# A change to a kernel

A Trainium2 kernel in raw Bass. Each change is traced through the code before it is run; then its result is given, and at the end why.

## The kernel

This version passes the check below. Parts that the changes do not touch are left out, as marked.

~~~python
from contextlib import ExitStack
import numpy as np
import concourse.bass as bass
from concourse import mybir
F32 = mybir.dt.float32
F32R = mybir.dt.float32r
I32 = mybir.dt.int32
ALU = mybir.AluOpType
ACT = mybir.ActivationFunctionType
AX_X = mybir.AxisListType.X
P = 128
QUAD = 4
RSQRT_SEED = float(0x5F3759DF)
MASKED = -1.0e37
START = 1
def rope_tables(n, dim, window):
    half = np.arange(0, dim, 2, dtype=np.float32)
# ... lines 18 to 34 left out
def adaln_ffn_program(nc, x, cond, wqT, bq, wk, bk, wvT, bv, woT, bo,
                      wqkv, q_scale, k_scale, wo, ln_g, ln_b, w1, b1, w2, b2, out):
    B, N, D = x.shape
    L, _, QKV = wqkv.shape
    HD = q_scale.shape[1]
    INNER = QKV // 3
    H = INNER // HD
    HID = w2.shape[1]
    CH = 16
    CHD = D // CH
    KT_ = D // P
    PAIRS = INNER // P
    TB = N // P
    TILES = B * TB
    BLOCKS = TILES // QUAD
    BPB = TB // QUAD
    HM = -(-HID // P)
    ROWS = [min(P, HID - m * P) for m in range(HM)]
    WIN = 3
    SLOTS = QUAD + WIN - 1
# ... lines 55 to 61 stand in the diff
    rope_dram = nc.inline_tensor(np.ascontiguousarray(rope).reshape(P, TB * 4 * HD), "rope_const").ap()
    mask_dram = nc.inline_tensor(band_masks().reshape(P, 3 * WIN * P), "mask_const").ap()
    head_of = (np.arange(D).reshape(KT_, P).T[:, :, None] // CHD == np.arange(CH)[None, None, :])
    headmask_dram = nc.inline_tensor(
        np.ascontiguousarray((head_of / np.sqrt(CHD)).astype(np.float32)).reshape(P, KT_ * CH), "headmask_const").ap()
    x_in = nc.dram_tensor("x_layer_in", (SROWS, D), F32).ap()
    x_mid = nc.dram_tensor("x_after_attention", (SROWS, D), F32).ap()
    x_rows = x.rearrange("b n d -> (b n) d")
    out_rows = out.rearrange("b n d -> (b n) d")
    ctx = ExitStack()
    sems = []
    def sem(name):
        sems.append(ctx.enter_context(nc.semaphore(name)))
        return sems[-1]
    def sb_in(stack):
        return lambda name, shape, dt=F32: stack.enter_context(nc.sbuf_tensor(name, shape, dt))
    def pair(sb, name, shape):
        return sb(name + "_hi", shape, F32R), sb(name + "_lo", shape, F32R)
    with ctx:
        sb = sb_in(ctx)
        ident = sb("ident", [P, P])
        f_last_cell = sb("f_last_cell", [P, 1])
        out_tiles = sb("out_tiles", [P, 2, D])
        bank = [ctx.enter_context(nc.psum_tensor(f"bank{i}", [P, 512], F32)) for i in range(2)]
        pt_banks = ctx.enter_context(nc.psum_tensor("bank23", [P, 2, 512], F32))
        bank += [pt_banks[:, 0, :], pt_banks[:, 1, :]]
        bank += [ctx.enter_context(nc.psum_tensor(f"bank{i}", [P, 512], F32)) for i in range(4, 8)]
        with ExitStack() as st:
            s = sb_in(st)
            c_wv = pair(s, "c_wv", [P, KT_, 2, CW])
            c_wo = pair(s, "c_wo", [P, KT_, D])
            c_wq = s("c_wq", [P, KT_, D])
            c_wk = s("c_wk", [P, KT_, D])
            c_wv_raw = s("c_wv_raw", [P, KT_, D])
# ... lines 96 to 101 left out
            c_bv = s("c_bv", [P, D])
            c_bo = s("c_bo", [P, D])
            c_qT = s("c_qT", [P, KT_, B])
            c_qblk = s("c_qblk", [P, KT_, B, CH])
            c_A = s("c_A", [P, KT_, B * CH])
            c_c = s("c_c", [P, B * CH])
            c_x = s("c_x", [P, QUAD, D])
            zero = s("zero", [P, D])
            c_xT = pair(s, "c_xT", [P, 2, KT_, P])
            c_att = s("c_att", [P, 2, CH])
            c_tmp = s("c_tmp", [P, 2, D])
            c_ctx = s("c_ctx", [P, 2, D])
            c_ctxT = pair(s, "c_ctxT", [P, 2, KT_, P])
# ... lines 115 to 145 left out
        with ExitStack() as st:
# ... lines 147 to 158 left out
            f_w1 = pair(s, "f_w1", [P, KT_, 2 * HID])
            f_w2 = pair(s, "f_w2", [P, HM, D])
            f_hraw = s("f_hraw", [P, 2, QUAD * P])
            f_hT = pair(s, "f_hT", [P, 2, KT_, QUAD * P])
            f_gate = s("f_gate", [P, 2, QUAD * P])
            f_uraw = s("f_uraw", [P, 2, QUAD * P])
            f_u = pair(s, "f_u", [P, 2, QUAD * P])
        waits_over = {eng.engine: sem(f"waits_over{i}") for i, eng in enumerate((nc.sync, nc.tensor, nc.vector, nc.gpsimd))}
        ident_in = sem("ident_in"); zero_set = sem("zero_set"); pads_out = sem("pads_out")
        c_q_in = sem("c_q_in"); c_bk_in = sem("c_bk_in"); c_bias_in = sem("c_bias_in"); c_wq_in = sem("c_wq_in"); c_wk_in = sem("c_wk_in")
        c_wv_in = sem("c_wv_in"); c_wo_in = sem("c_wo_in"); c_x_in = [sem(f"c_x_in{i}") for i in range(QUAD)]
        c_bk_set = sem("c_bk_set"); c_q_mm = sem("c_q_mm"); c_q_set = sem("c_q_set"); c_A_mm = sem("c_A_mm")
        c_A_set = sem("c_A_set"); c_wvo_hi = sem("c_wvo_hi"); c_wvo_lo = sem("c_wvo_lo"); c_Ab_hi = sem("c_Ab_hi")
        c_Ab_lo = sem("c_Ab_lo"); c_xT_mm = sem("c_xT_mm"); c_xT_hi = sem("c_xT_hi"); c_xT_lo = sem("c_xT_lo")
        c_v_mm = sem("c_v_mm"); c_att_add = sem("c_att_add"); c_att_set = sem("c_att_set"); c_v_biased = sem("c_v_biased")
        c_ctx_set = sem("c_ctx_set"); c_ctxT_mm = sem("c_ctxT_mm"); c_ctxT_hi = sem("c_ctxT_hi")
        c_ctxT_lo = sem("c_ctxT_lo"); c_o_mm = sem("c_o_mm"); c_o_set = sem("c_o_set")
        c_stored = [sem(f"c_stored{i}") for i in range(2)]
# ... lines 177 to 212 left out
        def row_of_tile(x):
            return x * P + x // TB
        def here(x):
            return 0 <= x < TILES
        def load_shifted(sp, src, dst, row, done):
            sp.dma_start(dst[:, 0:HALF], src[bass.ds(row + 1, P), 0:HALF]).then_inc(done, 16)
            sp.dma_start(dst[:, HALF:D], src[bass.ds(row, P), HALF:D]).then_inc(done, 16)
        def load_shifted_block(eng, src, dst, row, done):
            for half, first in ((slice(0, HALF), row + 1), (slice(HALF, D), row)):
                eng.dma_start(dst[:, :, half], src[bass.ds(first, QUAD * P), half].rearrange("(j p) d -> p j d", p=P))\
                   .then_inc(done, 16)
        def stage_up(eng, l, m):
            for side in range(2):
                c0 = side * HID + m * P
                eng.dma_start(f_stage1[:, m % 2, side, :, 0:ROWS[m]],
                              w1[bass.ds(l, 1), :, c0:c0 + ROWS[m]].rearrange("a (k p) n -> p (a k) n", p=P))\
                   .then_inc(f_stage1_in[m % 2], 16)
        def stage_down(eng, l, m):
            eng.dma_start(f_stage2[0:ROWS[m], m % 2, :],
                          w2[bass.ds(l, 1), m * P:m * P + ROWS[m], :].rearrange("a p n -> (a p) n"))\
# ... lines 233 to 235 left out
        assert HM == 11 and BLOCKS % 2 == 0
        def pair_of(u, what):
            return 4 + 2 * ((SLOT[what] + u * len(SLOT)) % 2)
        def waits_end(eng):
            eng.sem_inc(waits_over[eng.engine], 1)
        def three_passes(pe, dst, w, m, start, stop):
            pe.matmul(dst, w[0], m[0], start=start, stop=False)
            pe.matmul(dst, w[0], m[1], start=False, stop=False)
            return pe.matmul(dst, w[1], m[0], start=False, stop=stop)
        ctx.enter_context(nc.allow_non_contiguous_dma(reason="small vectors laid along the partitions"))
        block = ctx.enter_context(nc.Block())
# ... lines 247 to 252 stand in the diff
                        sp.dma_start(c_cond[:], cond).then_inc(c_q_in, 16)
                sp.dma_start(ident[:], ident_dram).then_inc(ident_in, 16)
                sp.dma_start(c_x[:, 0, :], x_rows[0:P, :]).then_inc(c_x_in[0], 16)
                sp.dma_start(c_bq[:], bq.rearrange("(k p) -> p k", p=P)).then_inc(c_q_in, 16)
                sp.dma_start(c_headmask[:], headmask_dram.rearrange("p (k h) -> p k h", k=KT_)).then_inc(c_q_in, 16)
                sp.dma_start(c_wv_raw[:], wvT.rearrange("(k p) n -> p k n", p=P)).then_inc(c_wv_in, 16)
                for r in range(1, QUAD):
                    sp.dma_start(c_x[:, r, :], x_rows[r * P:(r + 1) * P, :]).then_inc(c_x_in[r], 16)
                sp.dma_start(c_bv[:], bv.unsqueeze(0).to_broadcast([P, D])).then_inc(c_bias_in, 16)
                sp.dma_start(c_bo[:], bo.unsqueeze(0).to_broadcast([P, D])).then_inc(c_bias_in, 16)
                sp.wait_ge(zero_set, START + 1)
                for scratch in (x_in, x_mid):
                    for b in range(B):
                        sp.dma_start(scratch[b * BROWS:b * BROWS + 1, :], zero[0:1, :]).then_inc(pads_out, 16)
# ... lines 267 to 287 stand in the diff
                    sp.wait_ge(f_stored[i], START + l * (BLOCKS * 32))
                    waits_end(sp)
                sp.wait_ge(f_hT_lo, START + l * FHTS)
                sp.wait_ge(f_hT_hi, START + l * FHTS)
                waits_end(sp)
                def load_h(x):
                    if x >= QUAD:
                        sp.wait_ge(a_hT_mm, START + l * TILES + x - QUAD + 1)
                    load_shifted(sp, x_in, a_h[:, x % QUAD, :], row_of_tile(x), a_h_in[x % QUAD])
                def load_res(x):
                    if x >= 2:
                        sp.wait_ge(a_out_set, START + l * TILES + x - 1)
                    sp.dma_start(a_res[:, x % 2, :], x_in[row_of_tile(x) + 1:row_of_tile(x) + 1 + P, :])\
                      .then_inc(a_res_in[x % 2], 16)
                def store(x):
                    sp.wait_ge(a_out_set, START + l * TILES + x + 1)
                    sp.dma_start(x_mid[row_of_tile(x) + 1:row_of_tile(x) + 1 + P, :], out_tiles[:, x % 2, :])\
                      .then_inc(a_stored[x % 2], 16)
                def carry(blk):
                    g = l * TILES + (blk + 1) * QUAD
# ... lines 308 to 355 left out
            def feed(l):
# ... lines 357 to 369 left out
                for m in range(HM):
# ... lines 371 to 378 left out
                    if m == 0:
                        for side in range(2):
                            c0 = side * HID
# ... lines 382 to 387 left out
                        sp.dma_start(f_b2[:], b2[bass.ds(l, 1), :].to_broadcast([P, D])).then_inc(f_small_in, 16)
                for blk in range(0, BLOCKS):
# ... lines 390 to 398 left out
                    for j in range(QUAD):
                        sp.wait_ge(f_out_set, START + n * QUAD + j + 1)
                        sp.dma_start(x_in[bass.ds(row_of(blk, j) + 1, P), :], f_res[:, j, :]).then_inc(f_stored[j], 16)
                        sp.dma_start(out_rows[bass.ds((blk * QUAD + j) * P, P), :], f_res[:, j, :])\
# ... lines 403 to 407 left out
            for i in range(QUAD):
                sp.wait_ge(f_stored[i], START + L * (BLOCKS * 32))
            sp.wait_ge(f_h_in, START + L * (BLOCKS + 1) * 32)
        @block.tensor
        def _(pe):
            def transpose_tile(dst, src):
                for k in range(KT_):
                    mm = pe.transpose(dst[:, k * P:(k + 1) * P], src[:, k * P:(k + 1) * P], ident[:])
                return mm
            def condition():
                pe.wait_ge(c_q_in, START + 3 * 16)
                pe.wait_ge(c_wq_in, START + KT_ * 16)
                for m in range(KT_):
                    for k in range(KT_):
                        mm = pe.matmul(bank[6][:, m * B:(m + 1) * B], c_wq[:, k, m * P:(m + 1) * P], c_cond[:, k, :],
                                       start=(k == 0), stop=(k == KT_ - 1))
# ... lines 424 to 430 stand in the diff
                    for m in range(KT_):
                        mm = pe.matmul(bank[1][:, k * B * CH:(k + 1) * B * CH], c_wk[:, m, k * P:(k + 1) * P],
                                       c_qblk[:, m, :, :].rearrange("p b h -> p (b h)"),
                                       start=(m == 0), stop=(m == KT_ - 1))
                pe.wait_ge(c_bk_set, START + 1)
                for m in range(KT_):
                    mm = pe.matmul(bank[2][:, 0:B * CH], c_bk_wide[:, m, :],
# ... lines 438 to 506 stand in the diff
                def h_T(x):
                    pe.wait_ge(a_h_in[x % QUAD], START + (l * BLOCKS + x // QUAD + 1) * 32)
                    if x == 1:
# ... lines 510 to 524 left out
                def project(which, x, done):
# ... lines 526 to 528 left out
                    for k in range(KT_):
                        mm = three_passes(pe, work[:], [a_hT[i][:, x % 2, k, :] for i in range(2)],
                                          [a_w[which][i][:, k, :] for i in range(2)], k == 0, k == KT_ - 1)
                    mm.then_inc(done, 1)
# ... lines 533 to 548 left out
                def project_out(x):
# ... lines 550 to 558 left out
                    for k in range(PAIRS):
                        mm = three_passes(pe, work[:], [a_OT[i][:, k, :] for i in range(2)],
# ... lines 561 to 577 left out
                def p_T(x, i):
                    pe.wait_ge(a_P_set, START + (G + x) * H + 2 * i + 2)
                    pe.wait_ge(a_PT_lo, START + (G + x) * PAIRS + i)
                    for odd in range(2):
                        for kb in range(WIN):
                            mm = pe.transpose(pt_banks[:, odd, kb * P:(kb + 1) * P],
                                              a_P[:, (2 * i + odd) % 4, kb * P:(kb + 1) * P], ident[:])
                    mm.then_inc(a_PT_mm, 1)
                def pv(x, i):
# ... lines 587 to 592 left out
                    for odd in range(2):
                        h = 2 * i + odd
                        for kb in range(WIN):
                            mm = three_passes(pe, bank[4 + odd][0:HD, i * P:(i + 1) * P],
# ... lines 597 to 634 left out
            def feed(l):
                def h_T(k, dst):
                    for j in range(QUAD):
                        mm = pe.transpose(dst[:, j * P:(j + 1) * P], f_h[:, j, k * P:(k + 1) * P], ident[:])
# ... lines 639 to 642 left out
                def one_block(blk, u):
                    n = l * BLOCKS + blk
                    nh = l * FHTS + (blk + 1) * KT_
                    def up(m):
# ... lines 647 to 653 left out
                        for which, dst, done in ((0, pair_of(u, m), f_a_mm), (1, pair_of(u, m) + 1, f_g_mm)):
                            pe.wait_ge(f_w1_hi, START + l * HM + m + 1)
                            pe.wait_ge(f_w1_lo, START + l * HM + m + 1)
                            c0 = which * HID + m * P
                            for k in range(KT_):
                                mm = three_passes(pe, bank[dst][0:ROWS[m], :],
# ... lines 660 to 662 left out
                    def next_h_T(k):
                        if k == 0:
                            pe.wait_ge(f_h_normed, START + (l * (BLOCKS + 1) + blk + 2) * QUAD)
# ... lines 666 to 670 left out
                    def down(m):
# ... lines 672 to 675 left out
                        for j in range(QUAD):
                            if m == 0:
                                pe.wait_ge(f_out_set, START + n * QUAD)
                            mm = three_passes(pe, bank[j][:],
                                              [f_u[i][0:ROWS[m], m % 2, j * P:(j + 1) * P] for i in range(2)],
                                              [f_w2[i][0:ROWS[m], m, :] for i in range(2)], m == 0, m == HM - 1)
                        mm.then_inc(f_w2_mm, 1)
# ... lines 683 to 692 left out
                for two in range(0, BLOCKS // 2):
# ... lines 694 to 699 left out
        @block.scalar
        def _(act):
            def condition():
                act.dma_start(c_wk[:], wk.rearrange("(k p) n -> p k n", p=P)).then_inc(c_wk_in, 16)
# ... lines 704 to 749 stand in the diff
                turn, work = bank[6], bank[7]
                def square(which, x):
                    act.wait_ge((a_q_mm, a_k_mm)[which], START + G + x + 1)
                    act.wait_ge(a_ss_set, START + 2 * (G + x))
                    act.activation(a_sq[:, which, :], work[:], ACT.Square).then_inc((a_q_squared, a_k_squared)[which], 1)
                def q_copy(x):
                    act.wait_ge(a_q_rotated, START + G + x)
                    act.activation(a_qraw[:], work[:], ACT.Copy).then_inc(a_q_copied, 1)
                def k_copy(x):
                    act.wait_ge(a_k_rotated, START + G + x)
                    act.activation(a_kraw[:], work[:], ACT.Copy).then_inc(a_k_copied, 1)
                def h_T(x):
                    act.wait_ge(a_hT_mm, START + G + x + 1)
                    act.activation(a_hT[0][:, x % 2, :, :], quarters(turn[:]), ACT.Copy).then_inc(a_hT_hi, 1)
                def q_T(x):
                    act.wait_ge(a_QT_mm, START + G + x + 1)
                    act.activation(a_QT[0][:, x % 2, :, :], quarters(turn[:]), ACT.Copy).then_inc(a_QT_hi, 1)
                def k_T(x):
                    slot = x % QUAD + WIN - 1
                    act.wait_ge(a_KT_mm, START + G + x + 1)
                    act.activation(a_KT[0][:, :, slot * P:(slot + 1) * P], quarters(turn[:]), ACT.Copy).then_inc(a_KT_hi, 1)
                def value(x):
                    act.wait_ge(a_v_mm, START + G + x + 1)
                    act.activation(a_V[0][:, x % QUAD + WIN - 1, :], work[:], ACT.Copy).then_inc(a_V_hi, 1)
# ... lines 774 to 841 left out
            def feed(l):
# ... lines 843 to 851 left out
                for i in range(2):
                    act.wait_ge(a_stored[i], START + (l + 1) * (TILES // 2 * 16))
                for k in range(KT_):
                    act.wait_ge(f_hT_raw, START + l * FHTS + k + 1)
                    act.activation(f_hT[0][:, 0, k, :], f_hraw[:, k % 2, :], ACT.Copy).then_inc(f_hT_hi, 1)
                def one_block(blk, u):
                    n = l * BLOCKS + blk
                    act.wait_ge(f_hT_mm, START + l * FHTS + blk * KT_ + KT_)
                    load_shifted_block(act, x_mid, f_h, row_of(blk + 1, 0), f_h_in)
                    def h_T(k):
                        act.wait_ge(f_hT_raw, START + l * FHTS + (blk + 1) * KT_ + k + 1)
                        if k == 0:
                            act.wait_ge(f_g_mm, START + n * HM)
                        act.activation(f_hT[0][:, 1 - u, k, :], f_hraw[:, k % 2, :], ACT.Copy).then_inc(f_hT_hi, 1)
                    for m in range(HM):
                        act.wait_ge(f_g_mm, START + n * HM + m + 1)
                        act.wait_ge(f_u_raw, START + (n * HM + m - 1 if m >= 2 else n * HM))
                        act.activation(f_gate[0:ROWS[m], m % 2, :], bank[pair_of(u, m) + 1][0:ROWS[m], :], ACT.Gelu,
# ... lines 870 to 872 left out
                        act.activation(f_u[0][0:ROWS[m], m % 2, :], f_uraw[0:ROWS[m], m % 2, :], ACT.Copy)\
# ... lines 874 to 880 left out
                for two in range(0, BLOCKS // 2):
# ... lines 882 to 886 left out
                feed(l)
        @block.vector
        def _(dve):
            def condition():
                dve.memset(zero[:], 0.0).then_inc(zero_set, 1)
                dve.memset(f_last_cell[:], -1.0).then_inc(f_last_set, 1)
                dve.wait_ge(c_q_in, START + 3 * 16)
                dve.wait_ge(c_q_mm, START + 1)
                dve.tensor_tensor(c_qT[:], bank[6][:, 0:KT_ * B].rearrange("p (k b) -> p k b", k=KT_),
                                  c_bq[:].unsqueeze(2).to_broadcast([P, KT_, B]), ALU.add).then_inc(c_q_set, 1)
                dve.wait_ge(c_q_set, START + 1)
                dve.tensor_tensor(c_qblk[:], c_headmask[:].unsqueeze(2).to_broadcast([P, KT_, B, CH]),
                                  c_qT[:].unsqueeze(3).to_broadcast([P, KT_, B, CH]), ALU.mult).then_inc(c_q_set, 1)
# ... lines 900 to 981 stand in the diff
                turn, work = bank[6], bank[7]
                def sums(which, x):
                    dve.wait_ge((a_q_squared, a_k_squared)[which], START + G + x + 1)
                    dve.wait_ge(a_norms_set, START + G + x)
                    dve.tensor_reduce(a_ss[:, which * H:(which + 1) * H], a_sq[:, which, :].rearrange("p (h d) -> p h d", d=HD),
                                      AX_X, ALU.add).then_inc(a_ss_set, 1)
                def k_norm(x):
# ... lines 989 to 991 left out
                    dve.tensor_tensor(heads, heads, a_rs[:, H:2 * H].unsqueeze(2).to_broadcast([P, H, HD]), ALU.mult)\
                       .then_inc(a_k_normed, 1)
                def h_T(x):
                    dve.wait_ge(a_hT_hi, START + G + x + 1)
                    dve.tensor_tensor(a_hT[1][:, x % 2, :, :], quarters(turn[:]), a_hT[0][:, x % 2, :, :], ALU.subtract)\
                       .then_inc(a_hT_lo, 1)
                def q_T(x):
                    dve.wait_ge(a_QT_hi, START + G + x + 1)
                    dve.tensor_tensor(a_QT[1][:, x % 2, :, :], quarters(turn[:]), a_QT[0][:, x % 2, :, :], ALU.subtract).then_inc(a_QT_lo, 1)
                def k_T(x):
                    slot = x % QUAD + WIN - 1
                    dve.wait_ge(a_KT_hi, START + G + x + 1)
                    dve.tensor_tensor(a_KT[1][:, :, slot * P:(slot + 1) * P], quarters(turn[:]),
                                      a_KT[0][:, :, slot * P:(slot + 1) * P], ALU.subtract).then_inc(a_KT_lo, 1)
                def value(x):
                    slot = x % QUAD + WIN - 1
                    dve.wait_ge(a_V_hi, START + G + x + 1)
                    dve.tensor_tensor(a_V[1][:, slot, :], work[:], a_V[0][:, slot, :], ALU.subtract).then_inc(a_V_lo, 1)
# ... lines 1010 to 1196 left out
        def _(pool):
            def attention(l):
# ... lines 1199 to 1234 left out
                def rotate_k(x):
# ... lines 1236 to 1242 left out
                    pool.tensor_tensor(a_krot[:], a_krot[:], a_tmp[:], ALU.add).then_inc(a_k_rotated, 1)
# ... lines 1244 to 1257 left out
            def feed(l):
                for m in range(HM):
# ... lines 1260 to 1267 left out
                    for side in range(2):
                        lo = pool.tensor_tensor(wide(1)[:, side], raw[:, side], wide(0)[:, side], ALU.subtract)
                        if side == 0:
                            lo.then_inc(f_w1_hi, 1)
                        else:
                            lo.then_inc(f_w1_lo, 1)
# ... lines 1274 to 1276 left out
                        pool.tensor_copy(f_w2[0][0:ROWS[m], m, :], f_stage2[0:ROWS[m], m % 2, :]).then_inc(f_w2_hi, 1)
                    pool.wait_ge(f_w2_hi, START + l * HM + m + 1)
                    pool.tensor_tensor(f_w2[1][0:ROWS[m], m, :], f_stage2[0:ROWS[m], m % 2, :], f_w2[0][0:ROWS[m], m, :],
                                       ALU.subtract).then_inc(f_w2_lo, 1)
            for s in sems:
                pool.sem_inc(s, START)
            for l in range(0, L):
                attention(l)
                feed(l)
_INS = ["x", "cond_1024", "L0_cond_Wq", "L0_cond_bq", "L0_cond_Wk", "L0_cond_bk", "L0_cond_Wv", "L0_cond_bv",
        "L0_cond_Wo", "L0_cond_bo", "L0_ffn_wqkv", "L0_ffn_q_scale", "L0_ffn_k_scale", "L0_ffn_wo", "L0_ffn_ln_g",
        "L0_ffn_ln_b", "L0_ffn_w1", "L0_ffn_b1", "L0_ffn_w2", "L0_ffn_b2"]
# ... lines 1289 to 1306 left out
~~~

## The check

Each version is built for the chip and then run in the instruction-level simulator with its race detector on. The run must end, and the outputs must be finite and agree with the reference within bounds. A version can fail by a data race, a semaphore race, a deadlock, NaN or inf, wrong values, a read of memory that it has not written, or a refusal by the build. The simulator fills memory that was never written with NaN and refuses most reads of bytes that still belong to an earlier tile.

## Change 1, to the kernel above

~~~diff
--- before.py
+++ after.py
@@ -55,7 +55,8 @@
     HALF = D // 2
     BROWS = N + 1
     SROWS = B * BROWS + QUAD * P + 1
-    CW = HALF + CH // 2
+    CA = CH // 2
+    CW = CA + HALF + CA
     assert HD * 2 == P and D == 4 * P and INNER == 4 * P and TB % QUAD == 0 and CHD * CH == D
     ident_dram = nc.inline_tensor(np.eye(P, dtype=np.float32), "identity_const").ap()
     rope = rope_tables(N, HD, 256).reshape(TB, P, 4, HD).transpose(1, 0, 2, 3)
@@ -247,6 +248,10 @@
         @block.sync
         def _(sp):
             def condition():
+                def store(t):
+                    sp.wait_ge(c_o_set, START + t + 1)
+                    sp.dma_start(x_in[row_of_tile(t) + 1:row_of_tile(t) + 1 + P, :], out_tiles[:, t % 2, :])\
+                      .then_inc(c_stored[t % 2], 16)
                 for k in range(KT_):
                     sp.dma_start(c_wq[:, k, :], wqT[k * P:(k + 1) * P, :]).then_inc(c_wq_in, 16)
                     if k == 0:
@@ -267,21 +272,17 @@
                     for r in range(QUAD):
                         sp.dma_start(scratch[B * BROWS + r * P:B * BROWS + (r + 1) * P, :], zero[:]).then_inc(pads_out, 16)
                     sp.dma_start(scratch[SROWS - 1:SROWS, :], zero[0:1, :]).then_inc(pads_out, 16)
-                for b in range(B):
-                    for blk in range(0, BPB):
-                        tile0 = (b * BPB + blk) * QUAD
-                        for j in range(QUAD):
-                            sp.wait_ge(c_o_set, START + tile0 + j + 1)
-                            sp.dma_start(x_in[bass.ds(b * BROWS + 1 + (blk * QUAD + j) * P, P), :],
-                                         out_tiles[:, j % 2, :]).then_inc(c_stored[j % 2], 16)
-                            nxt = (b * BPB + blk + 1) if b + 1 < B else (b * BPB) + (blk + 1) % BPB
-                            sp.wait_ge(c_xT_mm, START + tile0 + j + 1)
-                            sp.dma_start(c_x[:, j, :], x_rows[bass.ds((nxt * QUAD + j) * P, P), :])\
-                              .then_inc(c_x_in[j], 16)
+                for t in range(TILES):
+                    if t + QUAD < TILES:
+                        sp.wait_ge(c_xT_mm, START + t + 1)
+                        sp.dma_start(c_x[:, t % QUAD, :], x_rows[(t + QUAD) * P:(t + QUAD + 1) * P, :])\
+                          .then_inc(c_x_in[t % QUAD], 16)
+                    if t >= 2:
+                        store(t - 2)
+                store(TILES - 2)
+                store(TILES - 1)
                 for i in range(2):
                     sp.wait_ge(c_stored[i], START + TILES // 2 * 16)
-                for j in range(QUAD):
-                    sp.wait_ge(c_x_in[j], START + (BLOCKS + 1) * 16)
                 sp.wait_ge(pads_out, START + 16 * 2 * (B + QUAD + 1))
             def attention(l):
                 for i in range(QUAD):
@@ -424,7 +425,7 @@
                 mm.then_inc(c_q_mm, 1)
                 pe.wait_ge(ident_in, START + 16)
                 pe.wait_ge(c_x_in[0], START + 16)
-                transpose_tile(bank[0], c_x[:, 0, :]).then_inc(c_xT_mm, 1)
+                transpose_tile(bank[7], c_x[:, 0, :]).then_inc(c_xT_mm, 1)
                 pe.wait_ge(c_q_set, START + 2)
                 pe.wait_ge(c_wk_in, START + 16)
                 for k in range(KT_):
@@ -438,69 +439,53 @@
                                    c_qblk[:, m, :, :].rearrange("p b h -> p (b h)"),
                                    start=(m == 0), stop=(m == KT_ - 1))
                 mm.then_inc(c_A_mm, 1)
-                for b in range(B):
-                    for blk in range(0, BPB):
-                        t0 = (b * BPB + blk) * QUAD
-                        n0 = b * BPB + blk
-                        def x_T(j):
-                            pe.wait_ge(c_x_in[j], START + (n0 + 1) * 16)
-                            pe.wait_ge(c_xT_lo, START + t0 + j)
-                            pe.wait_ge(c_xT_hi, START + t0 + j)
-                            transpose_tile(bank[0], c_x[:, j, :]).then_inc(c_xT_mm, 1)
-                        def v(j):
-                            pe.wait_ge(c_xT_hi, START + t0 + j + 1)
-                            pe.wait_ge(c_xT_lo, START + t0 + j + 1)
-                            if j < 2:
-                                pe.wait_ge(c_ctx_set, START + 2 * t0)
-                            else:
-                                pe.wait_ge(c_ctx_set, START + 2 * (t0 + j - 1))
-                            for half in range(2):
-                                for k in range(KT_):
-                                    mm = three_passes(pe, bank[2 + 2 * (j % 2) + half][:, 0:CW],
-                                                      [c_xT[i][:, j % 2, k, :] for i in range(2)],
-                                                      [c_wv[i][:, k, half, :] for i in range(2)],
-                                                      k == 0, k == KT_ - 1)
-                                mm.then_inc(c_v_mm, 1)
-                        def ctx_T(j):
-                            pe.wait_ge(c_ctx_set, START + 2 * (t0 + j + 1))
-                            pe.wait_ge(c_ctxT_lo, START + t0 + j)
-                            pe.wait_ge(c_ctxT_hi, START + t0 + j)
-                            transpose_tile(bank[1], c_ctx[:, j % 2, :]).then_inc(c_ctxT_mm, 1)
-                        def o(j):
-                            pe.wait_ge(c_ctxT_hi, START + t0 + j + 1)
-                            pe.wait_ge(c_ctxT_lo, START + t0 + j + 1)
-                            pe.wait_ge(c_wvo_hi, START + 2)
-                            pe.wait_ge(c_wvo_lo, START + 2)
-                            if j < 2:
-                                pe.wait_ge(c_o_set, START + t0)
-                            else:
-                                pe.wait_ge(c_o_set, START + t0 + j - 1)
-                            for k in range(KT_):
-                                mm = three_passes(pe, bank[6 + j % 2][:],
-                                                  [c_ctxT[i][:, j % 2, k, :] for i in range(2)],
-                                                  [c_wo[i][:, k, :] for i in range(2)], k == 0, k == KT_ - 1)
-                            mm.then_inc(c_o_mm, 1)
-                        if t0 > 0:
-                            x_T(0)
-                        pe.wait_ge(c_Ab_hi, START + b + 1)
-                        pe.wait_ge(c_Ab_lo, START + b + 1)
+                def x_T(t):
+                    pe.wait_ge(c_x_in[t % QUAD], START + (t // QUAD + 1) * 16)
+                    pe.wait_ge(c_xT_lo, START + t)
+                    transpose_tile(bank[6], c_x[:, t % QUAD, :]).then_inc(c_xT_mm, 1)
+                def v(t):
+                    b = t // TB
+                    pe.wait_ge(c_xT_hi, START + t + 1)
+                    pe.wait_ge(c_xT_lo, START + t + 1)
+                    if t >= 2:
+                        pe.wait_ge(c_ctx_set, START + t - 1)
+                    if t == 0:
+                        pe.wait_ge(c_Ab_hi, START + 1)
+                        pe.wait_ge(c_Ab_lo, START + 1)
                         pe.wait_ge(c_wvo_hi, START + 1)
                         pe.wait_ge(c_wvo_lo, START + 1)
-                        x_T(1)
-                        v(0)
-                        x_T(2)
-                        v(1)
-                        ctx_T(0)
-                        x_T(3)
-                        v(2)
-                        ctx_T(1)
-                        o(0)
-                        v(3)
-                        ctx_T(2)
-                        o(1)
-                        ctx_T(3)
-                        o(2)
-                        o(3)
+                    for half in range(2):
+                        for k in range(KT_):
+                            mm = three_passes(pe, bank[2 + 2 * (t % 2) + half][:, 0:CA + HALF],
+                                              [c_xT[i][:, t % 2, k, :] for i in range(2)],
+                                              [c_wv[i][:, k, half, b * CA:b * CA + CA + HALF] for i in range(2)],
+                                              k == 0, k == KT_ - 1)
+                        mm.then_inc(c_v_mm, 1)
+                def ctx_T(t):
+                    pe.wait_ge(c_ctx_set, START + t + 1)
+                    pe.wait_ge(c_ctxT_lo, START + t)
+                    transpose_tile(bank[7], c_ctx[:, t % 2, :]).then_inc(c_ctxT_mm, 1)
+                def o(t):
+                    pe.wait_ge(c_ctxT_hi, START + t + 1)
+                    pe.wait_ge(c_ctxT_lo, START + t + 1)
+                    if t == 0:
+                        pe.wait_ge(c_wvo_hi, START + 2)
+                        pe.wait_ge(c_wvo_lo, START + 2)
+                    if t >= 2:
+                        pe.wait_ge(c_o_set, START + t - 1)
+                    for k in range(KT_):
+                        mm = three_passes(pe, bank[t % 2][:], [c_ctxT[i][:, t % 2, k, :] for i in range(2)],
+                                          [c_wo[i][:, k, :] for i in range(2)], k == 0, k == KT_ - 1)
+                    mm.then_inc(c_o_mm, 1)
+                for t in range(TILES + 2):
+                    if t + 1 < TILES:
+                        x_T(t + 1)
+                    if t < TILES:
+                        v(t)
+                    if 0 <= t - 1 < TILES:
+                        ctx_T(t - 1)
+                    if t >= 2:
+                        o(t - 2)
             def attention(l):
                 G = l * TILES
                 turn, work = bank[6], bank[7]
@@ -704,46 +689,40 @@
                 act.dma_start(c_bk[:], bk.rearrange("(k p) -> p k", p=P)).then_inc(c_bk_in, 16)
                 act.dma_start(c_wo_raw[:], woT.rearrange("(k p) n -> p k n", p=P)).then_inc(c_wo_in, 16)
                 act.wait_ge(c_xT_mm, START + 1)
-                act.activation(c_xT[0][:, 0, :, :], bank[0][:].rearrange("p (k n) -> p k n", k=KT_),
+                act.activation(c_xT[0][:, 0, :, :], bank[7][:].rearrange("p (k n) -> p k n", k=KT_),
                                ACT.Copy).then_inc(c_xT_hi, 1)
                 for n, (raw_in, parts) in enumerate(((c_wv_in, None), (c_wo_in, None))):
                     act.wait_ge(raw_in, START + 16)
                     if n == 0:
                         for half in range(2):
-                            cp = act.activation(c_wv[0][:, :, half, 0:HALF],
+                            cp = act.activation(c_wv[0][:, :, half, CA:CA + HALF],
                                                 c_wv_raw[:, :, half * HALF:(half + 1) * HALF], ACT.Copy)
                     else:
+                        act.wait_ge(c_A_set, START + 1)
+                        for b in range(B):
+                            for half in range(2):
+                                a_part = act.activation(c_wv[0][:, :, half, b * (CA + HALF):b * (CA + HALF) + CA],
+                                                        c_A[:, :, b * CH + half * CA:b * CH + (half + 1) * CA], ACT.Copy)
+                        a_part.then_inc(c_Ab_hi, 1)
                         cp = act.activation(c_wo[0][:], c_wo_raw[:], ACT.Copy)
                     cp.then_inc(c_wvo_hi, 1)
-                for b in range(B):
-                    act.wait_ge(c_A_set, START + 1)
-                    if b > 0:
-                        act.wait_ge(c_v_mm, START + 2 * b * TB)
-                    for half in range(2):
-                        cp = act.activation(c_wv[0][:, :, half, HALF:CW],
-                                            c_A[:, :, b * CH + half * (CH // 2):b * CH + (half + 1) * (CH // 2)], ACT.Copy)
-                    cp.then_inc(c_Ab_hi, 1)
-                    for blk in range(0, BPB):
-                        t0 = (b * BPB + blk) * QUAD
-                        def x_T(j):
-                            act.wait_ge(c_xT_mm, START + t0 + j + 1)
-                            act.wait_ge(c_v_mm, START + (2 * (t0 if j < 2 else t0 + j - 1)))
-                            act.activation(c_xT[0][:, j % 2, :, :], bank[0][:].rearrange("p (k n) -> p k n", k=KT_),
-                                           ACT.Copy).then_inc(c_xT_hi, 1)
-                        def ctx_T(j):
-                            act.wait_ge(c_ctxT_mm, START + t0 + j + 1)
-                            act.wait_ge(c_o_mm, START + (t0 if j < 2 else t0 + j - 1))
-                            act.activation(c_ctxT[0][:, j % 2, :, :], bank[1][:].rearrange("p (k n) -> p k n", k=KT_),
-                                           ACT.Copy).then_inc(c_ctxT_hi, 1)
-                        if t0 > 0:
-                            x_T(0)
-                        x_T(1)
-                        x_T(2)
-                        ctx_T(0)
-                        x_T(3)
-                        ctx_T(1)
-                        ctx_T(2)
-                        ctx_T(3)
+                def x_T(t):
+                    act.wait_ge(c_xT_mm, START + t + 1)
+                    if t >= 2:
+                        act.wait_ge(c_v_mm, START + 2 * (t - 1))
+                    act.activation(c_xT[0][:, t % 2, :, :], bank[6][:].rearrange("p (k n) -> p k n", k=KT_),
+                                   ACT.Copy).then_inc(c_xT_hi, 1)
+                def ctx_T(t):
+                    act.wait_ge(c_ctxT_mm, START + t + 1)
+                    if t >= 2:
+                        act.wait_ge(c_o_mm, START + t - 1)
+                    act.activation(c_ctxT[0][:, t % 2, :, :], bank[7][:].rearrange("p (k n) -> p k n", k=KT_),
+                                   ACT.Copy).then_inc(c_ctxT_hi, 1)
+                for t in range(TILES + 1):
+                    if t + 1 < TILES:
+                        x_T(t + 1)
+                    if t >= 1:
+                        ctx_T(t - 1)
             def attention(l):
                 G = l * TILES
                 quarters = lambda ap: ap.rearrange("p (k n) -> p k n", k=4)
@@ -900,82 +879,75 @@
                 dve.wait_ge(c_bk_in, START + 16)
                 dve.tensor_copy(c_bk_wide[:], c_bk[:].unsqueeze(2).to_broadcast([P, KT_, P])).then_inc(c_bk_set, 1)
                 dve.wait_ge(c_xT_hi, START + 1)
-                dve.tensor_tensor(c_xT[1][:, 0, :, :], bank[0][:].rearrange("p (k n) -> p k n", k=KT_),
+                dve.tensor_tensor(c_xT[1][:, 0, :, :], bank[7][:].rearrange("p (k n) -> p k n", k=KT_),
                                   c_xT[0][:, 0, :, :], ALU.subtract).then_inc(c_xT_lo, 1)
                 dve.wait_ge(c_wvo_hi, START + 1)
                 for half in range(2):
-                    lo = dve.tensor_tensor(c_wv[1][:, :, half, 0:HALF], c_wv_raw[:, :, half * HALF:(half + 1) * HALF],
-                                           c_wv[0][:, :, half, 0:HALF], ALU.subtract)
+                    lo = dve.tensor_tensor(c_wv[1][:, :, half, CA:CA + HALF], c_wv_raw[:, :, half * HALF:(half + 1) * HALF],
+                                           c_wv[0][:, :, half, CA:CA + HALF], ALU.subtract)
                 lo.then_inc(c_wvo_lo, 1)
                 dve.wait_ge(c_A_mm, START + 1)
                 dve.tensor_copy(c_A[:], bank[1][:, 0:KT_ * B * CH].rearrange("p (k n) -> p k n", k=KT_))
                 dve.tensor_copy(c_c[:], bank[2][:, 0:B * CH]).then_inc(c_A_set, 1)
                 dve.wait_ge(c_A_set, START + 1)
+                dve.wait_ge(c_Ab_hi, START + 1)
                 for b in range(B):
-                    dve.wait_ge(c_Ab_hi, START + b + 1)
                     for half in range(2):
-                        lo = dve.tensor_tensor(c_wv[1][:, :, half, HALF:CW],
-                                               c_A[:, :, b * CH + half * (CH // 2):b * CH + (half + 1) * (CH // 2)],
-                                               c_wv[0][:, :, half, HALF:CW], ALU.subtract)
-                    lo.then_inc(c_Ab_lo, 1)
-                    if b == 0:
+                        c0 = b * (CA + HALF)
+                        lo = dve.tensor_tensor(c_wv[1][:, :, half, c0:c0 + CA],
+                                               c_A[:, :, b * CH + half * CA:b * CH + (half + 1) * CA],
+                                               c_wv[0][:, :, half, c0:c0 + CA], ALU.subtract)
+                lo.then_inc(c_Ab_lo, 1)
+                def x_T(t):
+                    dve.wait_ge(c_xT_hi, START + t + 1)
+                    dve.tensor_tensor(c_xT[1][:, t % 2, :, :], bank[6][:].rearrange("p (k n) -> p k n", k=KT_),
+                                      c_xT[0][:, t % 2, :, :], ALU.subtract).then_inc(c_xT_lo, 1)
+                def context(t):
+                    b, par = t // TB, t % 2
+                    dve.wait_ge(c_v_mm, START + 2 * (t + 1))
+                    v0, a0 = (CA, 0) if b == 0 else (0, HALF)
+                    vb = [bank[2 + 2 * par], bank[3 + 2 * par]]
+                    for half in range(2):
+                        hs = slice(half * CA, (half + 1) * CA)
+                        dve.tensor_tensor(c_att[:, par, hs], vb[half][:, a0:a0 + CA],
+                                          c_c[:, b * CH + half * CA:b * CH + (half + 1) * CA],
+                                          ALU.add).then_inc(c_att_add, 1)
+                    for half in range(2):
+                        cs = slice(half * HALF, (half + 1) * HALF)
+                        dve.tensor_tensor(c_tmp[:, par, cs], vb[half][:, v0:v0 + HALF], c_bv[:, cs], ALU.add)\
+                           .then_inc(c_v_biased, 1)
+                    dve.wait_ge(c_att_add, START + 2 * (t + 1))
+                    dve.tensor_scalar(c_att[:, par, :], c_att[:, par, :], 0.0, 1.0, ALU.max, ALU.min)\
+                       .then_inc(c_att_set, 1)
+                    dve.wait_ge(c_v_biased, START + 2 * (t + 1))
+                    dve.wait_ge(c_att_set, START + t + 1)
+                    if t >= 2:
+                        dve.wait_ge(c_ctxT_mm, START + t - 1)
+                    dve.tensor_tensor(c_ctx[:, par, :].rearrange("p (h d) -> p h d", h=CH),
+                                      c_tmp[:, par, :].rearrange("p (h d) -> p h d", h=CH),
+                                      c_att[:, par, :].unsqueeze(2).to_broadcast([P, CH, CHD]), ALU.mult)\
+                       .then_inc(c_ctx_set, 1)
+                def ctx_T(t):
+                    dve.wait_ge(c_ctxT_hi, START + t + 1)
+                    dve.tensor_tensor(c_ctxT[1][:, t % 2, :, :], bank[7][:].rearrange("p (k n) -> p k n", k=KT_),
+                                      c_ctxT[0][:, t % 2, :, :], ALU.subtract).then_inc(c_ctxT_lo, 1)
+                def o(t):
+                    dve.wait_ge(c_o_mm, START + t + 1)
+                    dve.wait_ge(c_stored[t % 2], START + t // 2 * 16)
+                    dve.tensor_tensor(out_tiles[:, t % 2, :], bank[t % 2][:], c_bo[:], ALU.add).then_inc(c_o_set, 1)
+                for t in range(TILES + 2):
+                    if t + 1 < TILES:
+                        x_T(t + 1)
+                    if t == 0:
                         dve.wait_ge(c_wvo_hi, START + 2)
                         dve.tensor_tensor(c_wo[1][:], c_wo_raw[:], c_wo[0][:], ALU.subtract).then_inc(c_wvo_lo, 1)
                         dve.wait_ge(c_bias_in, START + 2 * 16)
-                    for blk in range(0, BPB):
-                        t0 = (b * BPB + blk) * QUAD
-                        def x_T(j):
-                            dve.wait_ge(c_xT_hi, START + t0 + j + 1)
-                            dve.tensor_tensor(c_xT[1][:, j % 2, :, :], bank[0][:].rearrange("p (k n) -> p k n", k=KT_),
-                                              c_xT[0][:, j % 2, :, :], ALU.subtract).then_inc(c_xT_lo, 1)
-                        def context(j):
-                            dve.wait_ge(c_v_mm, START + 2 * (t0 + j + 1))
-                            par = j % 2
-                            vb = [bank[2 + 2 * par], bank[3 + 2 * par]]
-                            for half in range(2):
-                                hs = slice(half * (CH // 2), (half + 1) * (CH // 2))
-                                dve.tensor_tensor(c_att[:, par, hs], vb[half][:, HALF:CW],
-                                                  c_c[:, b * CH + half * (CH // 2):b * CH + (half + 1) * (CH // 2)],
-                                                  ALU.add).then_inc(c_att_add, 1)
-                            for half in range(2):
-                                cs = slice(half * HALF, (half + 1) * HALF)
-                                dve.tensor_tensor(c_tmp[:, par, cs], vb[half][:, 0:HALF], c_bv[:, cs], ALU.add)\
-                                   .then_inc(c_v_biased, 1)
-                            dve.wait_ge(c_att_add, START + 2 * (t0 + j + 1))
-                            dve.tensor_scalar(c_att[:, par, :], c_att[:, par, :], 0.0, 1.0, ALU.max, ALU.min)\
-                               .then_inc(c_att_set, 1)
-                            dve.wait_ge(c_v_biased, START + 2 * (t0 + j + 1))
-                            dve.wait_ge(c_att_set, START + t0 + j + 1)
-                            dve.wait_ge(c_ctxT_mm, START + (t0 if j < 2 else t0 + j - 1))
-                            dve.tensor_tensor(c_ctx[:, par, :].rearrange("p (h d) -> p h d", h=CH),
-                                              c_tmp[:, par, :].rearrange("p (h d) -> p h d", h=CH),
-                                              c_att[:, par, :].unsqueeze(2).to_broadcast([P, CH, CHD]), ALU.mult)\
-                               .then_inc(c_ctx_set, 2)
-                        def ctx_T(j):
-                            dve.wait_ge(c_ctxT_hi, START + t0 + j + 1)
-                            dve.tensor_tensor(c_ctxT[1][:, j % 2, :, :], bank[1][:].rearrange("p (k n) -> p k n", k=KT_),
-                                              c_ctxT[0][:, j % 2, :, :], ALU.subtract).then_inc(c_ctxT_lo, 1)
-                        def o(j):
-                            dve.wait_ge(c_o_mm, START + t0 + j + 1)
-                            dve.wait_ge(c_stored[j % 2], START + (t0 // 2 + j // 2) * 16)
-                            dve.tensor_tensor(out_tiles[:, j % 2, :], bank[6 + j % 2][:], c_bo[:], ALU.add).then_inc(c_o_set, 1)
-                        if t0 > 0:
-                            x_T(0)
-                        x_T(1)
-                        context(0)
-                        x_T(2)
-                        context(1)
-                        ctx_T(0)
-                        x_T(3)
-                        context(2)
-                        ctx_T(1)
-                        o(0)
-                        context(3)
-                        ctx_T(2)
-                        o(1)
-                        ctx_T(3)
-                        o(2)
-                        o(3)
+                    if t < TILES:
+                        context(t)
+                    if 0 <= t - 1 < TILES:
+                        ctx_T(t - 1)
+                    if t >= 2:
+                        o(t - 2)
             def attention(l):
                 G = l * TILES
                 quarters = lambda ap: ap.rearrange("p (k n) -> p k n", k=4)
~~~

### Trace

1. The diff, hunk by hunk.
- Constants: `CW` becomes `CA + HALF + CA`, which is 8 + 256 + 8 = 272 with D = 512 and CH = 16. `c_wv` widens.
- SP: a flat tile loop for loads of `c_x` and stores of `out_tiles`; the spare final load and its `c_x_in` wait go.
- PE: the tile 0 transpose moves to bank 7. `x_T` uses bank 6, `v` banks 2-5, `ctx_T` bank 7, `o` banks 0-1. Several waits are dropped or put behind `if t >= 2`.
- ACT: all A columns are written once, and `c_Ab_hi` is incremented once. The waits on `c_v_mm` and `c_o_mm` start at t = 2.
- DVE: the low parts of A are done once, the column offsets depend on b, `c_ctx_set` counts 1 per tile, and the loop is skewed.

2. Column layout. Columns 0:8 hold A of b = 0, 8:264 hold V, and 264:272 hold A of b = 1 (`b * (CA + HALF)`). The matmul reads `b * CA:b * CA + CA + HALF`: 0:264 for b = 0 and 8:272 for b = 1. In PSUM, b = 0 gives A at 0 and V at 8, matching `v0, a0 = (CA, 0)`. For b = 1, V is at 0 and A at 256, matching `(0, HALF)`. This needs B at most 2; the shape of x is not printed. Every column is written before v(0), which waits on `c_Ab_hi`, `c_Ab_lo`, `c_wvo_hi` and `c_wvo_lo`. The 264 output columns fit a 512-word bank. Growth is 256 bytes in each half of the pair.

3. DRAM rows. `row_of_tile(t) + 1` is t·P + t//TB + 1, equal to the old `b * BROWS + 1 + (blk * QUAD + j) * P`. Loads for tile t + 4 wait for `c_xT_mm` at START + t + 1, after the transpose that read the slot. `c_x_in[r]` reaches tile t's value START + (t//4 + 1)·16. Those places agree.

4. Does a cycle of waits exist? On iteration t PE runs x_T(t+1), v(t), ctx_T(t-1), o(t-2), and DVE takes the same order. At t = 0, ACT makes the high parts of A after `c_A_set`, then `c_wo` high, then x_T(1); DVE needs `c_Ab_hi`, then x_T(1). PE's x_T(1) needs only its load and the low part of tile 0. At t = 5, x_T(6) needs its load, issued in SP trip 2 after at most store(-1), so nothing blocks it; DVE o(3) waits for store(1), issued in SP trip 3 and gated by o(1). At the tail, t = TILES + 1 runs only o(TILES-1), and SP ends with store(TILES-1). No cycle.

5. Are the banks protected? x_T(t) waits only for `c_xT_lo` at START + t; DVE reaches that after waiting for `c_xT_hi`, so the ACT read is covered too. v(2) rewrites banks 2 and 3 after `c_ctx_set` START + 1, which follows context(0). o(2) rewrites bank 0 after `c_o_set` START + 1. Bank 1's A sums are copied before `c_A_set`, long before o(1). Bank 7 is free for ctx_T(0), since v(0) waited for both parts of tile 0. The attention reuse of banks 6 and 7 through h_T follows `a_h_in`, loaded after SP waited for every `c_stored`.

6. Are the SBUF slots protected? ACT x_T(t+1) waits for `c_v_mm` START + 2t, so v(t-1) has ended. ACT ctx_T(t) waits for `c_o_mm` START + t - 1. `c_ctx` waits for `c_ctxT_mm` START + t - 1. DVE's low parts follow through the high semaphores. Data order holds.

7. Next, the counts themselves. START is 1, given by Pool: `for s in sems: pool.sem_inc(s, START)`. Each semaphore traced below therefore has two producers, Pool and its own engine. A wait is unambiguous only if Pool's increment is ordered first, or if the target cannot be met without it. Which waits supplied that order before? The removed v(0) wait `pe.wait_ge(c_ctx_set, START + 2 * t0)` is START + 0 for tile 0: only Pool could meet it then. It also covered `c_v_mm`, earlier in the `sems` list. Similarly removed for tile 0, tile 1 or both: `c_v_mm` and `c_o_mm` at START + 0 on ACT, `c_ctxT_mm` on DVE, `c_ctxT_hi` and `c_o_set` on PE.

8. Trace `c_v_mm` now. DVE context(0) waits for START + 2 = 3. PE increments twice in v(0). v(1) needs `c_xT_hi` and `c_xT_lo` at START + 2, both produced before DVE reaches context(0), and has no `c_ctx_set` wait since t < 2. It adds two more. So 3 is met by Pool + v(0) + v(0), or by v(0) + v(0) + v(1) with no Pool increment. Does an earlier wait order Pool's increment? The latest semaphore in the list waited on by then is `c_xT_lo`, which stands just before `c_v_mm`. It does not cover it.

9. Trace `c_ctx_set`. PE ctx_T(0) waits for START + 1 = 2, after v(1) was issued. DVE context(0) and context(1) add one each, and context(1) has no wait on ctx_T(0). Pool plus context(0), or context(0) plus context(1), both meet it. DVE's earlier waits reach only `c_v_biased`, the entry before. The line that would settle it, `pe.wait_ge(c_ctxT_lo, START + t)`, comes after the wait.

10. Other semaphores. `c_ctxT_hi` and `c_ctxT_mm` are covered by the `c_ctxT_lo` START + 0 wait. `c_o_set` is covered by DVE's `c_stored` wait at START + 0. `c_o_mm` is exposed in the same manner: o(1) can follow o(0) before DVE's wait for START + 1. `c_wvo_hi` is safe: ACT first waits for `c_xT_mm` START + 1, later in the list, with one PE increment possible.

11. How harmful is this? With Pool late the waits only become stricter, so values stay right. But different increments can meet these waits, which is the definition of a semaphore race. The Trainium skill states that the engines are independent and synchronize only through semaphores, so Pool's early position in its program orders nothing.

12. Weighing. Layout, slots, banks and progress close. The removed START + 0 waits leave `c_v_mm` first, then `c_ctx_set` and `c_o_mm`, with increments from Pool and the producer unordered. The forecast is a semaphore race, met at the first context; the alternative is a pass, if the detector accepts the order actually run.

Verdict before the run: it fails with a semaphore race (chance of passing: 42 in 100).

### Result

The version failed with a semaphore race.

~~~text
SemaphoreRace: DVE (I-31719) waits for semaphore $130 c_v_mm >= 3, which can be met by Pool (I-39804) (incremented it to 1), PE (I-1554) (incremented it to 2), PE (I-1566) (incremented it to 3) and also by PE (I-1554) (incremented it to 2), PE (I-1566) (incremented it to 3), PE (I-1586) (incremented it to 4): on hardware the wait may pass after either.
~~~

## Trying a fix

Steps 8 and 9 found it: the message's DVE wait `c_v_mm >= 3` is context(0), I-39804 is Pool's START, I-1554 and I-1566 end v(0), and I-1586 belongs to v(1). Step 10 adds `c_o_mm`. PE must wait for `c_ctx_set` and `c_o_set` at START before v(0) and o(0).

~~~diff
--- before.py
+++ after.py
@@ -448,6 +448,5 @@
                     pe.wait_ge(c_xT_hi, START + t + 1)
                     pe.wait_ge(c_xT_lo, START + t + 1)
-                    if t >= 2:
-                        pe.wait_ge(c_ctx_set, START + t - 1)
+                    pe.wait_ge(c_ctx_set, START + max(t - 1, 0))
                     if t == 0:
                         pe.wait_ge(c_Ab_hi, START + 1)
@@ -472,6 +471,5 @@
                         pe.wait_ge(c_wvo_hi, START + 2)
                         pe.wait_ge(c_wvo_lo, START + 2)
-                    if t >= 2:
-                        pe.wait_ge(c_o_set, START + t - 1)
+                    pe.wait_ge(c_o_set, START + max(t - 1, 0))
                     for k in range(KT_):
                         mm = three_passes(pe, bank[t % 2][:], [c_ctxT[i][:, t % 2, k, :] for i in range(2)],
~~~

Before v(0) only Pool can raise `c_ctx_set` to START, and Pool has raised `c_v_mm` by then. Before o(0) the same holds for `c_o_set` and the earlier `c_o_mm`. Every later increment of these four then follows Pool's. No cycle arises, since Pool's increments wait for nothing. The waits for t of 2 and more keep their targets. What remains is a second fault that this one hid, in the left-out attention lines or in B. Chance of passing: 85 in 100.

The patched version passed the check.

The run confirms that the patch closes the reported race and that no second fault shows in the check; the patched version was not run on a chip. By the code the `c_ctx_set` wait before v(0) alone closes the race on `c_v_mm`: the `c_o_set` wait before o(0) comes after v(1) on PE, and it is there for `c_o_mm`. It cures the fault with true order. It gives up the guard on two waits of the change. At t = 1 both are redundant, after the same wait at t = 0. No run tested the `c_o_set` hunk alone, so its need is not proven.

## Why change 1 failed

The rule for a `>=` wait over increments of 1, as here, is that an increment which the wait did not count must be ordered after the wait, or after the increments that it counted. Count Pool's START and the two of v(0): the first increment of v(1) is ordered after neither Pool's nor the DVE wait. Before the change, PE's START + 0 waits supplied the order, on `c_ctx_set` before v(0) and on `c_o_set` before o(0), since only Pool could meet them there. Likely only the checker objects: START is in every target and Pool adds it once, so a late Pool only delays the waiting engine. Not run on a chip.

The trace in hindsight. The forecast before the first run was right, and step 8 decided it: its two sets of increments are those of the message. Step 2 left B open, since the shape of x is not printed. The result settles the `c_v_mm` doubt and step 12's alternative of a pass. It does not name `c_ctx_set` or `c_o_mm` from steps 9 and 10; by the code both are likely exposed, though no run shows either alone. The patched version orders Pool first for both. Step 11's "the waits only become stricter" fits the code.

To carry over. When a software-pipelining change drops or guards waits that look trivial at the first tiles, check whether a target equal to the start value was the only thing ordering the initialising increment before the producer's own increments, or before the wait that counts them.
